# A change to a kernel

A Trainium2 kernel in raw Bass. Each change is traced through the code before it is run; then its result is given, and at the end why.

## The inputs

From the reference program:

~~~python
kernel_name = 'mk_seq_postln_d1_jaxref_r8_7f47a7'
~~~

The reference program's inputs, by name, type and shape:

~~~text
L0_attn_x_BSE: float32 [4, 1024, 128]
L0_attn_w_q: float32 [128, 16, 64]
L0_attn_w_k: float32 [128, 16, 64]
L0_attn_w_v: float32 [128, 16, 64]
L0_attn_w_o: float32 [128, 16, 64]
L0_ffn_W_exp: float32 [128, 512]
L0_ffn_b_exp: float32 [512]
L0_ffn_up_weights: float32 [9, 256, 2, 2]
L0_ffn_up_bias: float32 [512]
L0_ffn_down_weights: float32 [9, 256, 2, 2]
L0_ffn_W_con: float32 [512, 128]
L0_ffn_b_con: float32 [128]
L0_ffn_down_bias: float32 [128]
~~~

## The kernel

This version passes the check below. Parts that the changes do not touch are left out, as marked.

~~~python
from contextlib import ExitStack
import concourse.bass as bass
from concourse import mybir
from concourse.alu_op_type import AluOpType as ALU
ACT = mybir.ActivationFunctionType
F32 = mybir.dt.float32
F32R = mybir.dt.float32r
AX_X = mybir.AxisListType.X
P = 128
B, S, D = 4, 1024, 128
H, K = 16, 64
PAIRS = H // 2
UNITS = B * PAIRS
TILES = S // P
CH = 512
CHUNKS = S // CH
TPC = CH // P
HID = 512
HT = HID // P
STAGES = 9
BLOCK_STAGES = 7
# ... lines 22 to 26 left out
START = [max(0, kt * P - qc * CH) for qc, kt in STEPS]
# ... lines 28 to 33 left out
FIRST_OF = [min(s for s in range(NS) if STEPS[s][0] == qc) for qc in range(CHUNKS)]
# ... lines 35 to 42 left out
assert sorted(s % NS for ss in PV_AFTER.values() for s in ss) == list(range(NS))
# ... lines 44 to 47 left out
MAXES += [("max", ((h, qt, part),)) for qt in range(TPC, TILES) for part in range(2) for h in range(2)
# ... lines 49 to 51 left out
FILL[0] = [[], [], [("proj", 1, 0)]]
FILL[1] = [[], [("proj", 0, 1), ("proj", 1, 1)], [("norm", 1)] + MAXES[0:1]]
# ... lines 54 to 61 left out
FILL[10] = [[("mt",)], [("proj", 0, 0)], []]
# ... lines 63 to 66 left out
FILLERS = [(s, place, f) for s in range(NS) for place in range(3) for f in FILL[s][place]]
EARLY = ("proj", 0, 0)
LAST_PROJ = ("proj", 1, 1)
assert sum(f[0] == "max" for _, _, f in FILLERS) == len(MAXES)
STAGE_UNIT = [1 + 5 * n // 3 for n in range(2 * STAGES + 1)]
COMPOSE = {}
for n in range(2 * STAGES):
    for part in range(3):
        unit = STAGE_UNIT[n] + (part == 2 and STAGE_UNIT[n + 1] > STAGE_UNIT[n] + 1)
        COMPOSE.setdefault((unit, COMPOSE_AFTER[0 if unit > STAGE_UNIT[n] else part]), []).append(3 * n + part)
assert all(len(ops) == 1 for ops in COMPOSE.values()) and max(unit for unit, _ in COMPOSE) < UNITS
# ... lines 78 to 83 stand in the diff
X1_AT = {("x1", g): (UNITS - 1, g + 2 + 4 * (g > 2), 2) for g in range(EARLY_GROUPS)} | {("w2", 0): (UNITS - 1, 11, 2)}
NORMALISE_AT = {t: ((t // TILES + 1) * PAIRS + 3 + t % TILES, 10) for t in range((B - 2) * TILES)}
NORMALISE_AT |= {t: ((B - 1) * PAIRS + 3 + t % TILES // 2, 9 + t % 2) for t in range((B - 2) * TILES, (B - 1) * TILES)}
DEVIATION_AT = {(b + 1) * PAIRS + 2: b for b in range(B - 1)}
OUT_BACK = {0: 1, 1: 2}
def unit_fillers(u):
    b, n = u // PAIRS, u % PAIRS
    rows = []
    for s, place, f in FILLERS:
        if f[0] == "norm":
            missing = u < 1
        elif f == EARLY:
            missing = u + 2 >= UNITS
        elif f[0] == "v":
            missing = u + 1 >= UNITS
        else:
            missing = u + 1 >= UNITS
        if not missing:
            rows.append(LAST_NORM_AT + (f,) if f[0] == "norm" and u == UNITS - 1 else (s, place, f))
# ... lines 103 to 109 stand in the diff
SCHEDULE, NUMBER, n = [], {}, len(PREFETCH)
for u in range(UNITS):
    SCHEDULE.append([])
    for s, place, f in unit_fillers(u):
        SCHEDULE[u].append((s, place, f, n))
        NUMBER[u, f] = n
        n += 1
NUMBER |= {(-1 - (i == len(PREFETCH) - 1) * 0, f): i for i, f in enumerate(PREFETCH[:-1])}
NUMBER |= {(-2, EARLY): 0, (-1, EARLY): len(PREFETCH) - 1}
LAST_NORM, LAST_OUT = n, n + 1
def fillers_at(u, s, place):
    return [(f, n) for at, p, f, n in SCHEDULE[u] if (at, p) == (s, place)]
NSC = 2
assert 2 * NS % NSC == 0 and LAST_PROJ in PREFETCH
def butterfly_op(eng, y, sides, w, stage, rows, part):
# ... lines 125 to 127 left out
    terms = [w[:, :, :, :, i] if rows else w[:, :, :, i, :] for i in range(2)]
# ... lines 129 to 132 left out
    if part == 2:
        return eng.tensor_tensor(pairs, sides[0], sides[1], ALU.add)
    src = pairs[:, :, :, part:part + 1].broadcast_to([y.shape[0], width // 2 // s, s, 2])
    return eng.tensor_tensor(sides[part], src, terms[part], ALU.mult)
def post_norm_layer(nc, x, w_q, w_k, w_v, w_o, W_exp, b_exp, up_w, up_b, down_w, W_con, b_con, down_b, out):
    ctx = ExitStack()
    with ctx:
        def sb(name, shape, dt=F32):
            return ctx.enter_context(nc.sbuf_tensor(name, shape, dt))
        def sem(name):
            return ctx.enter_context(nc.semaphore(name))
        X = sb("X", [P, B * TILES, D])
        XTH = sb("XTH", [P, 2 * S], F32R)
        XTL = sb("XTL", [P, 2 * S], F32R)
        WQKV = sb("WQKV", [P, 3, H * K])
        WOT = sb("WOT", [P, PAIRS, D])
        OT = sb("OT", [P, 3, CHUNKS, CH])
        QH = sb("QH", [P, 2, 2, S], F32R)
        QL = sb("QL", [P, 2, 2, S], F32R)
        KHL = sb("KHL", [P, 2, 2, S], F32R)
        KH1 = sb("KH1", [P, 2, 2, S], F32R)
        PR = sb("PR", [P, PRING, 2, CH])
        SUM = sb("SUM", [P, 3, 2, CH])
# ... lines 156 to 159 left out
        CMASK = sb("CMASK", [P, CH])
        IDN = sb("IDN", [P, P])
        ONES = sb("ONES", [P, K])
        R0 = sb("R0", [P, CH])
        R = sb("R", [P, CHUNKS, CH])
        RCOL = sb("RCOL", [P, 2, 4 * CH // P])
        RROW = nc.dram_tensor("RROW", [2, CHUNKS * CH], F32, kind="Internal").ap()
        MP = sb("MP", [P, 2 * TILES, 2])
        NEGM = sb("NEGM", [P, P])
        NROW = sb("NROW", [2 * TILES, P], F32R)
        MV = sb("MV", [P, B * TILES, 2])
        BS = sb("BS", [P, TPC, 6])
        RSTD = sb("RSTD", [P, B * TILES])
        HALF = sb("HALF", [P, B * TILES])
        W1 = sb("W1", [P, HID])
        SW = sb("SW", [P, 2 * HID])
        W2 = sb("W2", [P, HT, D])
        BC = sb("BC", [P, D])
        BIAS1 = sb("BIAS1", [P, HT])
        ot_flat = OT[:, :, :, :].rearrange("p a q c -> p (a q c)")
# ... lines 180 to 201 stand in the diff
        rows_set, ones_rows_set, bc_made = sem("rows_set"), sem("ones_rows_set"), sem("bc_made")
        idn_set = sem("idn_set")
        pool_passed, dve_passed = sem("pool_passed"), sem("dve_passed")
        pool_self, dve_self = sem("pool_self"), sem("dve_self")
        laid_made, laid_copied, xt_hi = sem("laid_made"), sem("laid_copied"), sem("xt_hi")
        half_set, eps_added = sem("half_set"), sem("eps_added")
        brow_made, rstd_made, w2_made, w2_copied = sem("brow_made"), sem("rstd_made"), sem("w2_made"), sem("w2_copied")
        weights_hi, weights_lo = sem("weights_hi"), sem("weights_lo")
        v_weights_hi, v_weights_lo = sem("v_weights_hi"), sem("v_weights_lo")
        work_ready = sem("work_ready")
        work_free = [sem(f"work_free{i}") for i in range(NWORK)]
        qk_hi = sem("qk_hi")
        dup_landed = [sem("dup_landed0"), sem("dup_landed1")]
        sums_out, sums_landed, recip_made = sem("sums_out"), sem("sums_landed"), sem("recip_made")
        recip_landed, inverse_landed = sem("recip_landed"), sem("inverse_landed")
        negm_made, nrow_made, m_landed = sem("negm_made"), sem("nrow_made"), sem("m_landed")
        scores_ready, exp_done, mask_done = sem("scores_ready"), sem("exp_done"), sem("mask_done")
        pv_done, add_done, o_free = sem("pv_done"), sem("add_done"), sem("o_free")
        h1_added, stats_made = sem("h1_added"), sem("stats_made")
        x1_made, x1t_made, x1t_copied = sem("x1_made"), sem("x1t_made"), sem("x1t_copied")
# ... lines 222 to 232 stand in the diff
        x_tiles = x.rearrange("b (t p) d -> p (b t) d", p=P)
        out_tiles = out.rearrange("b (t p) d -> p (b t) d", p=P)
        def tokens_of(u):
            return u // PAIRS % 2 * S
        def v_units(u):
            return (u + 1, 4, 0) if u % 2 else (u, 2, TPC)
        def values(u, kt):
            return VLO[:, u % 4, kt, :] if kt < TPC else VHI[:, u % 2, kt - TPC, :]
        def keys_of(part, qt):
            lo = part * CH
            return lo, min(CH, (qt + 1) * P - lo)
        def ones_sums(unit, qc):
            return SUM[:, (unit * CHUNKS + qc) % 3, :, :]
        def attended(pair, qc):
            return OT[:, pair % 3, qc, :]
        def prob(unit, s, n=None):
            qc, kt = STEPS[s]
            n = CH - START[s] if n is None else n
            return PR[:, (unit * NS + s) % PRING, :, 0:n]
# ... lines 252 to 266 stand in the diff
            for st in range(STAGES):
                w = up_w[st:st + 1].rearrange("s k i o -> s (k i o)")
                if st < BLOCK_STAGES:
# ... lines 270 to 276 stand in the diff
                for c in range(CHUNKS):
                    cols = slice(c * CH, (c + 1) * CH)
                    sp.wait_ge(qk_hi, (unit * 2 * CHUNKS + (2 * c + 1)))
                    for h, src, dst in ((0, A, Bh), (1, Bh, A)):
                        sp.dma_start(QH[dst, par, h, cols].bitcast(F32), QH[src, par, h, cols].bitcast(F32))\
                            .then_inc(dup_landed[c], 16)
                    sp.wait_ge(qk_hi, (unit * 2 * CHUNKS + (2 * c + 2)))
                    for h, half in ((0, A), (1, Bh)):
                        sp.dma_start(KH1[half, par, h, cols].bitcast(F32), KHL[half, par, h, cols].bitcast(F32))\
                            .then_inc(dup_landed[c], 16)
            def rows(unit):
                par = unit % 2
                sp.wait_ge(nrow_made, (unit + 1))
                for h in range(2):
                    row = K if h == 0 else 0
                    dst = QL[row:row + 1, par, h, :].rearrange("a (t c) -> a t c", t=TILES)
                    sp.dma_start(dst.bitcast(F32), NROW[h * TILES:(h + 1) * TILES, :].bitcast(F32)).then_inc(m_landed, 16)
            def inverses(unit):
                sp.wait_ge(sums_out, unit + 1)
                sp.dma_start(RCOL[:, 0, :], R0[0:P:P // 4, :].rearrange("a (p e) -> a p e", p=P // 4)).then_inc(sums_landed, 16)
                sp.wait_ge(recip_made, unit + 1)
                sp.wait_ge(o_free, unit * CHUNKS + O_CREDIT)
                sp.dma_start(RROW.rearrange("h (p e) -> (h p) e", p=K), RCOL[:, 1, :]).then_inc(recip_landed, 16)
                sp.wait_ge(recip_landed, unit * 16 + 16)
                for h in range(2):
                    sp.dma_start(R[h * K:(h + 1) * K, :, :].rearrange("p q c -> p (q c)"),
# ... lines 303 to 318 stand in the diff
                    rows(u + 1)
                for n in range(2 * STAGES):
                    if STAGE_UNIT[n] - 1 == u:
                        stage_weights(n)
            inverses(UNITS - 1)
            sp.wait_ge(m_landed, 32 * UNITS)
            for c in range(CHUNKS):
                sp.wait_ge(dup_landed[c], 64 * UNITS)
            for g in range(B * CHUNKS):
                sp.wait_ge(out_made, (g + 1) * TPC)
                sp.dma_start(out_tiles[:, g * TPC:(g + 1) * TPC, :],
                             X[:, g * TPC:(g + 1) * TPC, :]).then_inc(out_stored, 16)
            sp.wait_ge(out_stored, 16 * B * CHUNKS)
        @block.gpsimd
        def _(pool):
            nc.gpsimd.memset(IDN[:], 0.0).then_inc(pool_self, 1)
            nc.gpsimd.memset(CMASK[:], 0.0).then_inc(pool_self, 1)
            pool.wait_ge(pool_self, 1)
            nc.gpsimd.affine_select(out=IDN[:], in_=IDN[:], compare_op=ALU.not_equal, fill=1.0, base=0,
                                    pattern=[[-1, P]], channel_multiplier=1).then_inc(idn_set, 1)
            pool.wait_ge(pool_self, 2)
            nc.gpsimd.affine_select(out=CMASK[:, CH - P:], in_=CMASK[:, CH - P:], compare_op=ALU.is_ge, fill=LOWEST,
                                    base=0, pattern=[[-1, P]], channel_multiplier=1).then_inc(consts_set, 1)
            nc.gpsimd.memset(ONES[:], 1.0).then_inc(consts_set, 1)
            nc.gpsimd.memset(HALF[:], -0.5).then_inc(half_set, 1)
            pool.wait_ge(half_set, 1)
            nc.gpsimd.memset(KH1[K:P, :, 0, :].bitcast(F32), 1.0).then_inc(ones_rows_set, 1)
            pool.wait_ge(ones_rows_set, 1)
            nc.gpsimd.memset(KH1[0:K, :, 1, :].bitcast(F32), 1.0).then_inc(ones_rows_set, 1)
            pool.wait_ge(ones_rows_set, 2)
            pool.sem_inc(add_done, ADD_CREDIT)
            pool_n = 2
            pool.wait_ge(in_b, 32)
            pool.wait_ge(in_rows, 16 * STAGES)
            for st in range(STAGES):
                y, scratch, w = (BLOCKS, block_scratch, inner_w[st]) if st < BLOCK_STAGES else \
                    (BROW, row_scratch, outer_w[st - BLOCK_STAGES])
                if st == BLOCK_STAGES:
                    pool.sem_inc(blocks_done, 1)
                    pool.wait_ge(brow_in, 16)
# ... lines 359 to 363 left out
            nc.gpsimd.tensor_tensor(BROW[:, :], BROW[:, :], up_b_row, ALU.add).then_inc(brow_made, 1)
            fill = nc.gpsimd.to_reg(0.0)
            def mask(unit, s):
# ... lines 367 to 369 left out
                pool.sem_inc(pool_passed, 1)
# ... lines 371 to 373 left out
            def add(unit, s):
# ... lines 375 to 382 left out
                if kt > 1:
                    pool.wait_ge(add_done, (unit * (NA) + (adds_until(s) + ADD_CREDIT)))
                    nc.gpsimd.tensor_tensor(total, total, prob(unit, s), ALU.add).then_inc(add_done, 1)
# ... lines 386 to 388 left out
                first = prob(unit, FIRST_OF[qc])
                if START[s]:
                    pool.sem_inc(pool_passed, 1)
                    nc.gpsimd.tensor_copy(ones_sums(unit, qc)[:, :, 0:START[s]], first[:, :, 0:START[s]]).then_inc(add_done, 1)
                nc.gpsimd.tensor_tensor(total, first[:, :, START[s]:], prob(unit, s), ALU.add).then_inc(add_done, 1)
            def compose(n):
                st, part = n // 3, n % 3
# ... lines 396 to 402 stand in the diff
                    pool.wait_ge(composed, n)
                y, stage = (W1[:, :], st) if st < STAGES else (w2t, 2 * STAGES - 1 - st)
                butterfly_op(nc.gpsimd, y, None, SW[:, :], stage, st < STAGES, part).then_inc(composed, 1)
            deviations = [0]
            def deviation(lo, hi):
                rs = RSTD[:, lo:hi]
                nc.gpsimd.tensor_scalar(rs, MV[:, lo:hi, 1], EPS, None, ALU.add).then_inc(eps_added, 1)
                deviations[0] += 1
                pool.wait_ge(eps_added, deviations[0])
                nc.gpsimd.tensor_tensor(rs, rs, HALF[:, 0:hi - lo], ALU.pow).then_inc(rstd_made, 1)
            for u in range(UNITS):
                if u in DEVIATION_AT:
                    b = DEVIATION_AT[u]
                    pool.wait_ge(stats_made, (b + 1) * TILES)
                    deviation(b * TILES, (b + 1) * TILES)
                for s in range(NS):
                    mask(u, s)
                    if s > 0:
                        add(u, s - 1)
                    for n in COMPOSE.get((u, s), []):
                        compose(n)
                add(u, NS - 1)
            pool.wait_ge(stats_made, B * TILES)
            deviation((B - 1) * TILES, B * TILES)
            for g in range(B * CHUNKS):
                pool.wait_ge(x1_made, (g + 1) * TPC)
                pool.wait_ge(stats_made, (B * CHUNKS + g + 1) * TPC)
                deviation(g * TPC, (g + 1) * TPC)
# ... lines 431 to 450 stand in the diff
                lay(n)
            def take_work(at):
                if at >= NWORK:
                    pe.wait_ge(work_free[at % NWORK], at // NWORK)
                return WORK[at % NWORK]
            def evacuated(at):
                pe.wait_ge(work_free[at % NWORK], (at // NWORK + 1))
            def filler(u, f, at):
                w = take_work(at)
                if f[0] == "proj":
# ... lines 461 to 464 left out
                    cols = slice(tokens_of(unit) + c * CH, tokens_of(unit) + (c + 1) * CH)
                    nc.tensor.matmul(w[:, :], WST[:, 0, n, :], XTH[:, cols], start=True, stop=False)
                    nc.tensor.matmul(w[:, :], WST[:, 1, n, :], XTH[:, cols], start=False, stop=False)
                    t = nc.tensor.matmul(w[:, :], WST[:, 0, n, :], XTL[:, cols], start=False, stop=True)
                elif f[0] == "v":
# ... lines 470 to 472 left out
                    for i in range(2):
                        lo = tokens_of(unit) + (tile + 2 * f[1] + i) * P
                        out = w[:, i * 2 * P:(i + 1) * 2 * P]
                        nc.tensor.matmul(out, XTH[:, lo:lo + P], WSV[:, 0, :], start=True, stop=False)
                        nc.tensor.matmul(out, XTH[:, lo:lo + P], WSV[:, 1, :], start=False, stop=False)
                        t = nc.tensor.matmul(out, XTL[:, lo:lo + P], WSV[:, 0, :], start=False, stop=True)
                elif f[0] == "max":
                    pieces = f[1]
                    unit, nxt = u + 1, (u + 1) % 2
                    for c in range(CHUNKS):
                        if f == MAXES[c * CHUNK0_MAXES]:
                            evacuated(NUMBER[u - (c == 0), ("proj", 0, c)])
                            evacuated(NUMBER[u, ("proj", 1, c)])
                            pe.wait_ge(dup_landed[c], (unit + 1) * 64)
                    at_col = 0
                    for h, qt, part in pieces:
                        lo, n = keys_of(part, qt)
                        t = nc.tensor.matmul(w[:, at_col:at_col + n], QH[:, nxt, h, qt * P:(qt + 1) * P],
                                             KHL[:, nxt, h, lo:lo + n], start=True, stop=True)
                        at_col += n
                elif f[0] == "mt":
# ... lines 494 to 499 stand in the diff
                    _, qc, last = f
                    pe.wait_ge(o_free, last * CHUNKS + qc + 1 + O_CREDIT)
                    for k in range(TPC):
                        for pair in (last - 1, last):
                            t = nc.tensor.matmul(w[:, k * P:(k + 1) * P], attended(pair, qc)[:, k * P:(k + 1) * P],
                                                 WOT[:, pair % PAIRS, :], start=pair < last, stop=pair == last)
                elif f[0] == "x1":
# ... lines 507 to 512 stand in the diff
                        t = nc.tensor.transpose(w[:, i * P:(i + 1) * P], w2t[:, i * P:(i + 1) * P], IDN[:])
                else:
                    norm(w, u - 1)
                    return
                t.then_inc(work_ready, 1)
            def norm(w, unit):
                pe.wait_ge(add_done, (unit + 1) * NA + ADD_CREDIT)
                M = P // 4
                for h in range(2):
                    for qc in range(CHUNKS):
                        at_row = (h * CHUNKS + qc) * M
                        t = nc.tensor.matmul(w[at_row:at_row + M, :], ONES[:, 0:M], ones_sums(unit, qc)[:, h, :],
                                             start=True, stop=True)
                t.then_inc(work_ready, 1)
            def scores(unit, s):
                qc, kt = STEPS[s]
                par = unit % 2
                q0, n = qc * CH + START[s], CH - START[s]
                for h in range(2):
                    use = 2 * s + h
                    dst = SC[use % NSC][:, 0:n]
# ... lines 534 to 542 left out
            def fill(u, s, place):
                for f, n in fillers_at(u, s, place):
                    filler(u, f, n)
            def pv(unit, s):
                qc, kt = STEPS[s]
                n = CH - START[s]
# ... lines 549 to 555 left out
                for h in range(2):
                    t = nc.tensor.matmul(O[qc][h * K:(h + 1) * K, START[s]:], values(unit, kt)[:, h * K:(h + 1) * K],
                                         p[:, h, :], start=kt == 0, stop=s == LAST_OF[qc])
                t.then_inc(pv_done, 1)
            def window(u):
                for s in range(NS):
                    scores(u, s)
                    fill(u, s, BEHIND)
                    for ps in PV_AFTER.get(s, []):
                        if ps >= 0:
                            pv(u, ps)
# ... lines 567 to 586 stand in the diff
                pv(UNITS - 1, s)
            norm(take_work(LAST_NORM), UNITS - 1)
            pe.wait_ge(exp_done, UNITS * 2 * NS + EXP_CREDIT)
            def transpose_x1(g):
                for i in range(TPC):
                    pe.wait_ge(x1_made, g * TPC + i + 1)
                    t = nc.tensor.transpose(O[g % 2][:, i * P:(i + 1) * P], X[:, g * TPC + i, :], IDN[:])
                t.then_inc(x1t_made, 1)
            def up(g):
                pe.wait_ge(x1t_copied, g + 1)
                for t_ in range(HT):
                    if g == 0 and t_ >= 2:
                        evacuated(LAST_NORM - 3 + t_)
                    if g > 0:
                        pe.wait_ge(gelu_done, (g - 1) * HT + t_ + 1)
                    nc.tensor.matmul(hid_banks[t_], W1[:, t_ * P:(t_ + 1) * P], x1T[g % EARLY_GROUPS], start=True,
                                     stop=True).then_inc(hid_ready, 1)
            def down(g):
                pe.wait_ge(gelu_done, (g + 1) * HT)
                if g < 2:
                    evacuated(LAST_OUT + g)
                    evacuated(NUMBER[UNITS - 1, ("w2", 0)])
                else:
                    pe.wait_ge(h2_made, g - 1)
                for i in range(TPC):
                    for t_ in range(HT):
                        t = nc.tensor.matmul(y_banks[g % 2][:, i * P:(i + 1) * P], G[g % (DOWN_LAG + 1)][:, t_, i * P:(i + 1) * P],
                                             W2[:, t_, :], start=t_ == 0, stop=t_ == HT - 1)
# ... lines 615 to 619 left out
            for g in range(DOWN_LAG, B * CHUNKS):
                up(g)
                down(g - DOWN_LAG)
                if EARLY_GROUPS <= g + 2 < B * CHUNKS:
                    transpose_x1(g + 2)
            for g in range(B * CHUNKS - DOWN_LAG, B * CHUNKS):
                down(g)
        @block.scalar
        def _(act):
            def hi(dst, src):
                return nc.scalar.activation(dst, src, ACT.Copy)
            def stage_weights(unit):
                col = unit % PAIRS * P
                hi(WST[:, 0, :, :], WQKV[:, 0:2, col:col + P]).then_inc(weights_hi, 1)
            def stage_v_weights(unit):
                col = unit % PAIRS * P
                hi(WSV[:, 0, :], WQKV[:, 2, col:col + 2 * P]).then_inc(v_weights_hi, 1)
# ... lines 637 to 651 stand in the diff
                    _, n, c = f
                    nxt = (u + 1 + (f == EARLY)) % 2
                    cols = slice(c * CH, (c + 1) * CH)
                    T = QH if n == 0 else KHL
                    hi(T[0:K, nxt, 0, cols], w[0:K, :])
                    hi(T[K:P, nxt, 1, cols], w[K:P, :]).then_inc(qk_hi, 1)
                elif f[0] == "v":
# ... lines 659 to 663 left out
                    hi(dst, w[:, :].rearrange("p (t u k) -> p t u k", t=2, u=2)).then_inc(free, 1)
                elif f[0] == "lay":
                    lo = f[1] % 2 * S + f[2] * 2 * P
                    hi(XTH[:, lo:lo + 2 * P], w[:, 0:2 * P]).then_inc(xt_hi, 1)
                else:
# ... lines 669 to 671 left out
                    act.sem_inc(free, 1)
            def exp(unit, s, h):
                qc, kt = STEPS[s]
                n, use = CH - START[s], 2 * s + h
                act.wait_ge(scores_ready, (unit * (2 * NS) + (use + 1)))
                if h == 0:
                    before, back = (s - PRING, 0) if s >= PRING else (s - PRING + NS, -NA)
                    act.wait_ge(pv_done, (unit * (NS) + (s + 1 - PRING + PV_CREDIT)))
                    act.wait_ge(add_done, (unit * (NA) + (adds_reading(before) + back + ADD_CREDIT)))
                nc.scalar.activation(prob(unit, s)[:, h, :], SC[use % NSC][:, 0:n], ACT.Exp,
# ... lines 682 to 696 stand in the diff
                    exp(u, s, 0)
                    for place in range(3):
                        for f, n in fillers_at(u, s, place):
                            evacuate(u, f, n)
                            if f != LAST_PROJ or u + 2 < UNITS:
                                staged(u, f)
                        if place == BETWEEN:
                            exp(u, s, 1)
            evacuate(UNITS, ("norm", 1), LAST_NORM)
            for g in range(B * CHUNKS):
                for t_ in range(HT):
                    act.wait_ge(hid_ready, g * HT + t_ + 1)
                    if t_ == 0 and g > DOWN_LAG:
                        act.wait_ge(y_ready, g - DOWN_LAG)
                    nc.scalar.activation(G[g % (DOWN_LAG + 1)][:, t_, :], hid_banks[t_], ACT.Gelu,
                                         bias=BIAS1[:, t_:t_ + 1]).then_inc(gelu_done, 1)
        @block.vector
        def _(dve):
            links = [0]
            def link(op):
                links[0] += 1
                op.then_inc(dve_self, 1)
                dve.wait_ge(dve_self, links[0])
            def lo(dst, src, hi_part):
                return nc.vector.tensor_tensor(dst, src, hi_part.bitcast(F32), ALU.subtract)
            nc.vector.memset(QL[K:P, :, 0, :].bitcast(F32), 0.0)
            nc.vector.memset(QL[0:K, :, 1, :].bitcast(F32), 0.0)
# ... lines 724 to 745 stand in the diff
                lo(WST[:, 1, :, :], WQKV[:, 0:2, col:col + P], WST[:, 0, :, :]).then_inc(weights_lo, 1)
            def stage_v_low(unit):
                col = unit % PAIRS * P
# ... lines 749 to 755 stand in the diff
                w = WORK[at % NWORK]
                free = work_free[at % NWORK]
                if f[0] == "proj":
                    _, n, c = f
                    unit = u + 1 + (f == EARLY)
                    nxt = unit % 2
                    done = {(0, 0): 1, (1, 0): 2, (0, 1): 3, (1, 1): 4}[(n, c)]
                    dve.wait_ge(qk_hi, unit * 4 + done)
                    cols = slice(c * CH, (c + 1) * CH)
                    A, Bh = slice(0, K), slice(K, P)
                    if n == 0:
                        lo(QL[A, nxt, 0, cols], w[A, :], QH[A, nxt, 0, cols])
                        op = lo(QL[Bh, nxt, 1, cols], w[Bh, :], QH[Bh, nxt, 1, cols])
                    else:
                        lo(KHL[Bh, nxt, 0, cols], w[A, :], KHL[A, nxt, 0, cols])
                        op = lo(KHL[A, nxt, 1, cols], w[Bh, :], KHL[Bh, nxt, 1, cols])
                    op.then_inc(free, 1)
                elif f[0] == "max":
                    pieces = f[1]
                    dve.wait_ge(work_ready, at + 1)
                    at_col = 0
                    for h, qt, part in pieces:
                        _, n = keys_of(part, qt)
                        cell = MP[:, h * TILES + qt, part:part + 1]
                        cols = w[:, at_col:at_col + n]
                        at_col += n
                        if (part + 1) * TPC > qt:
                            op = nc.vector.tensor_tensor_reduce(cols, cols, CMASK[:, CH - n:], 1.0, LOWEST,
                                                                ALU.add, ALU.max, cell)
                        else:
                            op = nc.vector.tensor_reduce(cell, cols, AX_X, ALU.max)
                    op.then_inc(free, 1)
                    if f == MAXES[-1]:
                        dve.wait_ge(free, at // NWORK + 1)
                        nc.vector.tensor_reduce(NEGM[:, 0:2 * TILES], MP[:, :, :], AX_X, ALU.max,
                                                negate=True).then_inc(negm_made, 1)
                elif f[0] == "mt":
                    dve.wait_ge(work_ready, at + 1)
                    if u >= 0:
                        dve.wait_ge(m_landed, (u + 1) * 32)
                    nc.vector.tensor_copy(NROW[:, :], w[0:2 * TILES, 0:P]).then_inc(nrow_made, 1)
# ... lines 797 to 803 stand in the diff
                    _, qc, last = f
                    first = last // PAIRS * TILES + qc * TPC
                    dve.wait_ge(work_ready, at + 1)
                    xs = X[:, first:first + TPC, :]
                    nc.vector.tensor_tensor(xs, w[:, :].rearrange("p (t d) -> p t d", t=TPC), xs, ALU.add).then_inc(free, 1)
                    if last % PAIRS < PAIRS - 1:
                        return
                    dve.wait_ge(free, at // NWORK + 1)
                    for t in range(first, first + TPC):
                        nc.vector.bn_stats(BS[:, t - first, :], X[:, t, :]).then_inc(h1_added, 1)
                    dve.wait_ge(h1_added, first + TPC)
                    for t in range(first, first + TPC):
                        nc.vector.bn_aggr(MV[:, t, :], BS[:, t - first, :]).then_inc(stats_made, 1)
                elif f[0] == "x1":
                    g = f[1]
                    dve.wait_ge(work_ready, at + 1)
                    nc.vector.tensor_copy(x1T[g], w[:, :]).then_inc(x1t_copied, 1)
# ... lines 821 to 826 stand in the diff
            def add_bc(g):
                xs = X[:, g * TPC:(g + 1) * TPC, :]
                bc = BC[:, :].rearrange("p (a d) -> p a d", a=1).broadcast_to([P, TPC, D])
                link(nc.vector.tensor_tensor(xs, xs, bc, ALU.add))
            def normalise_tile(t, done):
                nc.vector.tensor_scalar(X[:, t, :], X[:, t, :], MV[:, t, 0:1], RSTD[:, t:t + 1],
                                        ALU.subtract, ALU.mult).then_inc(done, 1)
# ... lines 834 to 839 left out
            def scale(unit):
                dve.wait_ge(inverse_landed, unit * 32 + 32)
                for qc in range(CHUNKS):
                    nc.vector.tensor_tensor(attended(unit, qc), O[qc][:, :], R[:, qc, :], ALU.mult).then_inc(o_free, 1)
            def window(u):
                for s in range(NS):
                    for at, _, f, n in SCHEDULE[u]:
                        if at != s:
# ... lines 848 to 856 left out
                    if s == (SCALE_AFTER if u < UNITS - 1 else LAST_SCALE) and u > 0:
                        scale(u - 1)
                    for t, when in NORMALISE_AT.items():
                        if when == (u, s):
                            dve.wait_ge(rstd_made, t // TILES + 1)
                            normalise_tile(t, x1_made)
            dve.wait_ge(consts_set, 1)
# ... lines 864 to 883 stand in the diff
            scale(UNITS - 1)
            for qc in range(CHUNKS):
                consume(UNITS + qc, ("out", qc, UNITS - 1), LAST_OUT + qc)
            def residual(g):
                dve.wait_ge(y_ready, g + 1)
                xs = X[:, g * TPC:(g + 1) * TPC, :]
                nc.vector.tensor_tensor(xs, y_banks[g % 2][:, :].rearrange("p (t d) -> p t d", t=TPC), xs,
                                        ALU.add).then_inc(h2_made, 1)
                dve.wait_ge(h2_made, g + 1)
                for i in range(TPC):
                    nc.vector.bn_stats(BS[:, i, :], X[:, g * TPC + i, :]).then_inc(h1_added, 1)
                dve.wait_ge(h1_added, (B * CHUNKS + g + 1) * TPC)
                for i in range(TPC):
                    nc.vector.bn_aggr(MV[:, g * TPC + i, :], BS[:, i, :]).then_inc(stats_made, 1)
            def result(g):
                dve.wait_ge(rstd_made, B + g + 1)
                normalise(g, out_made)
            dve.wait_ge(rstd_made, B)
            for g in range(EARLY_GROUPS, B * CHUNKS):
                normalise(g, x1_made)
            for g in range(B * CHUNKS):
# ... lines 905 to 907 left out
                if g + EARLY_GROUPS < B * CHUNKS:
                    copy_x1t(g + EARLY_GROUPS)
            result(B * CHUNKS - 1)
# ... lines 911 to 913 left out
_OUTS = [((B, S, D), "float32")]
def kernel(**inputs):
# ... lines 916 to 925 left out
    for i, (shape, dtype) in enumerate(_OUTS):
# ... lines 927 to 932 left out
~~~

## The check

Each version is built for the chip and then run in the instruction-level simulator with its race detector on. The run must end, and the outputs must be finite and agree with the reference within bounds. A version can fail by a data race, a semaphore race, a deadlock, NaN or inf, wrong values, a read of memory that it has not written, or a refusal by the build. The simulator fills memory that was never written with NaN and refuses most reads of bytes that still belong to an earlier tile.

## Change 1, to the kernel above

~~~diff
--- before.py
+++ after.py
@@ -78,6 +78,7 @@
 NWORK = 4
 LAY_UNITS = TILES // 2
 LAY_AT = (8, 2)
+ONCE_AT = {("wo", 0): (3, 2), ("wo", 1): (6, 2), ("bias", 0): (9, 2), ("con", 0): (10, 2)}
 EARLY_GROUPS = 2 * (B - 1)
 LAST_NORM_AT = (1, 1)
 LAST_SCALE = 4
@@ -103,7 +104,9 @@
     if u >= 2:
         rows.append(OUT_AT[u % 2] + (("out", u % 2, u - OUT_BACK[u % 2]),))
     rows += [(s, place, f) for f, (unit, s, place) in X1_AT.items() if unit == u]
-    if 0 < b < B - 1 and n < LAY_UNITS:
+    if u == 0:
+        rows += [(s, place, f) for f, (s, place) in ONCE_AT.items()]
+    if b < B - 1 and n < LAY_UNITS:
         rows.append(LAY_AT + (("lay", b + 1, n),))
     return sorted(rows, key=lambda row: row[:2])
 PREFETCH = [("proj", 0, 0), ("v", 0), ("proj", 1, 0), ("proj", 0, 1), ("v", 1), ("proj", 1, 1)] + MAXES + [("mt",), ("proj", 0, 0)]
@@ -180,22 +183,23 @@
         inner_w = [ot_flat[0:HT, st * 2 * P:(st + 1) * 2 * P] for st in range(BLOCK_STAGES)]
         BLOCKS = R[0:HT, 0, 0:P]
         w_raw = PR[:, :, :, :].rearrange("p a h c -> p (a h c)")
-        wo_nat = w_raw[:, 0:1024]
-        wcon_nat = w_raw[:, 1024:1536].rearrange("p (t d) -> p t d", t=HT)
-        up_b_row = w_raw[0:1, 2048:2048 + HID]
-        outer_w = [w_raw[0:1, 3072 + i * S:3072 + (i + 1) * S] for i in range(STAGES - BLOCK_STAGES)]
+        wo_nat = ot_flat[:, BLOCK_STAGES * 2 * P:BLOCK_STAGES * 2 * P + PAIRS * P]
+        wcon_nat = R[:, 1, :].rearrange("p (t d) -> p t d", t=HT)
         fly = SUM[:, :, :, :].rearrange("p a h c -> p (a h c)")
         block_scratch, row_scratch = fly[0:HT, 0:2 * P], fly[0:1, 0:2 * HID]
-        down_row = w_raw[:, 2560:2560 + D]
+        outer_w = [fly[0:1, (1 + i) * 2 * CH:(2 + i) * 2 * CH] for i in range(STAGES - BLOCK_STAGES)]
+        down_row = SW[:, 0:D]
         BROW = R0[0:1, :]
         w2t = W2[:, :, :].rearrange("p t d -> p (t d)")
+        up_b_row = w2t[0:1, :]
         x1T = [WQKV[:, g // 2, g % 2 * CH:(g % 2 + 1) * CH] for g in range(EARLY_GROUPS)]
         G = [w_raw[:, i * HT * CH:(i + 1) * HT * CH].rearrange("p (t c) -> p t c", t=HT) for i in range(DOWN_LAG + 1)]
         SC = [ctx.enter_context(nc.psum_tensor(f"SC{i}", [P, CH], F32)) for i in range(NSC)]
         O = [ctx.enter_context(nc.psum_tensor(f"O{i}", [P, CH], F32)) for i in range(2)]
         WORK = [ctx.enter_context(nc.psum_tensor(f"WORK{i}", [P, CH], F32)) for i in range(NWORK)]
-        in_x, in_w = [sem("in_x0"), sem("in_x1")], sem("in_w")
+        in_x, in_w, in_first = [sem(f"in_x{i}") for i in range(B + 1)], sem("in_w"), sem("in_first")
         in_exp, in_wo, in_con, in_b, in_bc = sem("in_exp"), sem("in_wo"), sem("in_con"), sem("in_b"), sem("in_bc")
+        con_copied = sem("con_copied")
         in_rows, blocks_done, brow_in = sem("in_rows"), sem("blocks_done"), sem("brow_in")
         stage_in, composed = sem("stage_in"), sem("composed")
         consts_set = sem("consts_set")
@@ -222,11 +226,7 @@
         hid_ready, gelu_done, y_ready, h2_made = sem("hid_ready"), sem("gelu_done"), sem("y_ready"), sem("h2_made")
         out_made, out_stored = sem("out_made"), sem("out_stored")
         EXP_CREDIT, PV_CREDIT, ADD_CREDIT, O_CREDIT = NSC, PRING, PRING + 2, 2
-        LAY = [("x", g) for g in range(2 * CHUNKS)] + [("wo", g) for g in range(CHUNKS)] + [("con", 0)]
-        def lays_after(n):
-            return [CHUNKS + (n - 8) // 2] if n >= 8 and n % 2 == 0 and CHUNKS + (n - 8) // 2 < len(LAY) else []
-        assert CHUNKS + (len(PREFETCH) - 9) // 2 >= len(LAY)
-        lay_banks = [SC[0][:, :], SC[1][:, :], O[0][:, :], O[1][:, :]]
+        lay_banks = [SC[0][:, :], SC[1][:, :]]
         hid_banks = [SC[0][:, :], SC[1][:, :], WORK[(LAST_NORM - 1) % NWORK][:, :],
                      WORK[LAST_NORM % NWORK][:, :]]
         y_banks = [WORK[LAST_OUT % NWORK], WORK[(LAST_OUT + 1) % NWORK]]
@@ -252,15 +252,19 @@
         block = ctx.enter_context(nc.Block())
         @block.sync
         def _(sp):
-            sp.dma_start(X[:, 0:TILES, :], x_tiles[:, 0:TILES, :]).then_inc(in_x[0], 16)
-            for n, w in enumerate((w_q, w_k, w_v)):
-                sp.dma_start(WQKV[:, n, :], w.rearrange("e h k -> e (h k)")).then_inc(in_w, 16)
+            sp.dma_start(X[:, 0:TPC, :], x_tiles[:, 0:TPC, :]).then_inc(in_x[0], 16)
+            weights = [w.rearrange("e h k -> e (h k)") for w in (w_q, w_k, w_v)]
+            first = [P, P, 2 * P]
+            for n, w in enumerate(weights):
+                sp.dma_start(WQKV[:, n, 0:first[n]], w[:, 0:first[n]]).then_inc(in_first, 16)
+            sp.dma_start(X[:, TPC:TILES, :], x_tiles[:, TPC:TILES, :]).then_inc(in_x[1], 16)
             sp.dma_start(BLOCKS, b_exp.rearrange("(a n) -> a n", a=HT)).then_inc(in_b, 16)
             sp.dma_start(up_b_row, up_b.rearrange("(a n) -> a n", a=1)).then_inc(in_b, 16)
-            sp.dma_start(W1[:, :], W_exp).then_inc(in_exp, 16)
             def stage_weights(n):
                 if n > 0:
                     sp.wait_ge(composed, 3 * n)
+                else:
+                    sp.wait_ge(bc_made, 1)
                 w, st = (up_w, n) if n < STAGES else (down_w, 2 * STAGES - 1 - n)
                 src = w[st:st + 1].rearrange("a k i o -> a (k i o)").broadcast_to([P, 2 * HID])
                 sp.dma_start(SW[:, :], src).then_inc(stage_in, 16)
@@ -270,7 +274,8 @@
                     sp.dma_start(inner_w[st], w.rearrange("s (a n) -> (s a) n", a=HT)).then_inc(in_rows, 16)
                 else:
                     sp.dma_start(outer_w[st - BLOCK_STAGES], w).then_inc(in_rows, 16)
-            sp.dma_start(X[:, TILES:, :], x_tiles[:, TILES:, :]).then_inc(in_x[1], 16)
+            for n, w in enumerate(weights):
+                sp.dma_start(WQKV[:, n, first[n]:], w[:, first[n]:]).then_inc(in_w, 16)
             def copies(unit):
                 par = unit % 2
                 A, Bh = slice(0, K), slice(K, P)
@@ -303,16 +308,21 @@
                                  RROW[h:h + 1, :].broadcast_to([K, CHUNKS * CH])).then_inc(inverse_landed, 16)
             copies(0)
             sp.sem_inc(sums_landed, 16)
-            sp.wait_ge(blocks_done, 1)
-            sp.dma_start(BROW, BLOCKS).then_inc(brow_in, 16)
             sp.dma_start(wo_nat, w_o.rearrange("e h k -> e (h k)")).then_inc(in_wo, 16)
             sp.dma_start(wcon_nat, W_con.rearrange("(t p) d -> p t d", p=P)).then_inc(in_con, 16)
             sp.dma_start(BC[:, :], b_con.rearrange("(a n) -> a n", a=1).broadcast_to([P, D])).then_inc(in_bc, 16)
             sp.dma_start(down_row, down_b.rearrange("(a n) -> a n", a=1).broadcast_to([P, D])).then_inc(in_bc, 16)
+            sp.wait_ge(blocks_done, 1)
+            sp.dma_start(BROW, BLOCKS).then_inc(brow_in, 16)
+            sp.dma_start(W1[:, :], W_exp).then_inc(in_exp, 16)
+            sp.dma_start(X[:, TILES:2 * TILES, :], x_tiles[:, TILES:2 * TILES, :]).then_inc(in_x[2], 16)
             rows(0)
             for u in range(UNITS):
                 if u + 1 < UNITS:
                     copies(u + 1)
+                if u < 2:
+                    sp.dma_start(X[:, (u + 2) * TILES:(u + 3) * TILES, :],
+                                 x_tiles[:, (u + 2) * TILES:(u + 3) * TILES, :]).then_inc(in_x[u + 3], 16)
                 if u > 0:
                     inverses(u - 1)
                 if u + 1 < UNITS:
@@ -396,7 +406,7 @@
                 if n == 0:
                     pool.wait_ge(in_exp, 16)
                 if n == 3 * STAGES:
-                    pool.wait_ge(laid_copied, len(LAY))
+                    pool.wait_ge(con_copied, 1)
                 if part == 0:
                     pool.wait_ge(stage_in, 16 * (st + 1))
                 if n > 0 and part != 1:
@@ -431,20 +441,9 @@
         @block.tensor
         def _(pe):
             def lay(n):
-                what, g = LAY[n]
-                if what == "x":
-                    pe.wait_ge(in_x[g >= CHUNKS], 16)
-                    tiles = [X[:, g * TPC + i, :] for i in range(TPC)]
-                elif what == "wo":
-                    pe.wait_ge(in_wo, 16)
-                    tiles = [wo_nat[:, (g * TPC + i) * P:(g * TPC + i + 1) * P] for i in range(TPC)]
-                else:
-                    pe.wait_ge(in_con, 16)
-                    tiles = [wcon_nat[:, i, :] for i in range(HT)]
-                if n >= 4:
-                    pe.wait_ge(laid_copied, n - 3)
-                for i, tile in enumerate(tiles):
-                    t = nc.tensor.transpose(lay_banks[n % 4][:, i * P:(i + 1) * P], tile, IDN[:])
+                pe.wait_ge(in_x[n], 16)
+                for i in range(TPC):
+                    t = nc.tensor.transpose(lay_banks[n][:, i * P:(i + 1) * P], X[:, n * TPC + i, :], IDN[:])
                 t.then_inc(laid_made, 1)
             pe.wait_ge(idn_set, 1)
             for n in range(CHUNKS):
@@ -494,6 +493,7 @@
                     pe.wait_ge(negm_made, u + 2)
                     t = nc.tensor.transpose(w[:, 0:P], NEGM[:, :], IDN[:])
                 elif f[0] == "lay":
+                    pe.wait_ge(in_x[f[1] + 1], 16)
                     for i in range(2):
                         t = nc.tensor.transpose(w[:, i * P:(i + 1) * P], X[:, f[1] * TILES + 2 * f[2] + i, :], IDN[:])
                 elif f[0] == "out":
@@ -507,6 +507,19 @@
                     pe.wait_ge(x1_made, (f[1] + 1) * TPC)
                     for i in range(TPC):
                         t = nc.tensor.transpose(w[:, i * P:(i + 1) * P], X[:, f[1] * TPC + i, :], IDN[:])
+                elif f[0] == "wo":
+                    pe.wait_ge(in_wo, 16)
+                    for i in range(TPC):
+                        pr = f[1] * TPC + i
+                        t = nc.tensor.transpose(w[:, i * P:(i + 1) * P], wo_nat[:, pr * P:(pr + 1) * P], IDN[:])
+                elif f[0] == "con":
+                    pe.wait_ge(in_con, 16)
+                    for i in range(HT):
+                        t = nc.tensor.transpose(w[:, i * P:(i + 1) * P], wcon_nat[:, i, :], IDN[:])
+                elif f[0] == "bias":
+                    pe.wait_ge(brow_made, 1)
+                    for i in range(HT):
+                        t = nc.tensor.matmul(w[:, i:i + 1], BROW[:, i * P:(i + 1) * P], ONES[0:1, 0:1], start=True, stop=True)
                 elif f[0] == "w2":
                     pe.wait_ge(composed, 6 * STAGES)
                     for i in range(HT):
@@ -567,20 +580,13 @@
                         elif u > 0:
                             pv(u - 1, NS + ps)
                     fill(u, s, LATE)
-            pe.wait_ge(laid_copied, CHUNKS)
+            pe.wait_ge(consts_set, 2)
+            pe.wait_ge(ones_rows_set, 2)
             for n, f in enumerate(PREFETCH):
+                for c in range(CHUNKS):
+                    if f in (("proj", 0, c), ("v", c)):
+                        pe.wait_ge(laid_copied, c + 1)
                 filler(-2 if n == 0 else -1, f, n)
-                for job in lays_after(n):
-                    lay(job)
-            pe.wait_ge(consts_set, 2)
-            pe.wait_ge(brow_made, 1)
-            pe.wait_ge(laid_copied, len(LAY) - 3)
-            for i in range(HT):
-                t = nc.tensor.matmul(lay_banks[len(LAY) % 4][:, i:i + 1], BROW[:, i * P:(i + 1) * P], ONES[0:1, 0:1],
-                                     start=True, stop=True)
-            t.then_inc(laid_made, 1)
-            pe.wait_ge(ones_rows_set, 2)
-            pe.wait_ge(laid_copied, len(LAY) + 1)
             for u in range(UNITS):
                 window(u)
             for s in PV_LEFT:
@@ -637,15 +643,15 @@
             nc.scalar.preload_act_table_set("natural_log_exp_and_others")
             def lay(n):
                 act.wait_ge(laid_made, n + 1)
-                hi(XTH[:, n * CH:(n + 1) * CH], lay_banks[n % 4]).then_inc(xt_hi, 1)
-            for n in range(CHUNKS):
-                lay(n)
-            act.wait_ge(in_w, 48)
+                hi(XTH[:, n * CH:(n + 1) * CH], lay_banks[n]).then_inc(xt_hi, 1)
+            act.wait_ge(in_first, 48)
             stage_weights(0)
+            lay(0)
             stage_v_weights(0)
+            lay(1)
             def evacuate(u, f, at):
                 w, free = WORK[at % NWORK], work_free[at % NWORK]
-                if f[0] in ("max", "mt", "out", "x1", "w2"):
+                if f[0] in ("max", "mt", "out", "x1", "w2", "wo", "con", "bias"):
                     return
                 act.wait_ge(work_ready, at + 1)
                 if f[0] == "proj":
@@ -682,15 +688,14 @@
                                      scale=K ** -0.5).then_inc(exp_done, 1)
             def staged(u, f):
                 if f == LAST_PROJ:
+                    if u < 0:
+                        act.wait_ge(in_w, 48)
                     stage_weights(u + 2)
                 if f == ("v", 1) and u % 2 == 0 and u + 2 < UNITS:
                     stage_v_weights(u + 2)
             act.wait_ge(rows_set, 1)
             for n, f in enumerate(PREFETCH):
                 evacuate(-2 if n == 0 else -1, f, n)
-                for job in lays_after(n):
-                    if LAY[job][0] == "x":
-                        lay(job)
                 staged(-1, f)
             for u in range(UNITS):
                 for s in range(NS):
@@ -724,22 +729,8 @@
             nc.vector.memset(NEGM[:], 0.0)
             nc.vector.memset(MP[:], LOWEST).then_inc(rows_set, 1)
             def lay(n):
-                what, g = LAY[n]
-                bank = lay_banks[n % 4]
-                if what == "x":
-                    dve.wait_ge(xt_hi, n + 1)
-                    op = lo(XTL[:, g * CH:(g + 1) * CH], bank, XTH[:, g * CH:(g + 1) * CH])
-                else:
-                    dve.wait_ge(laid_made, n + 1)
-                    if what == "wo":
-                        op = nc.vector.tensor_copy(WOT[:, g * TPC:(g + 1) * TPC, :],
-                                                   bank.rearrange("p (t d) -> p t d", t=TPC))
-                    else:
-                        op = nc.vector.tensor_copy(w2t, bank)
-                op.then_inc(laid_copied, 1)
-            for n in range(CHUNKS):
-                lay(n)
-            dve.wait_ge(in_w, 48)
+                dve.wait_ge(xt_hi, n + 1)
+                lo(XTL[:, n * CH:(n + 1) * CH], lay_banks[n], XTH[:, n * CH:(n + 1) * CH]).then_inc(laid_copied, 1)
             def stage_low(unit):
                 col = unit % PAIRS * P
                 dve.wait_ge(weights_hi, unit + 1)
@@ -749,7 +740,9 @@
                 dve.wait_ge(v_weights_hi, unit // 2 + 1)
                 lo(WSV[:, 1, :], WQKV[:, 2, col:col + 2 * P], WSV[:, 0, :]).then_inc(v_weights_lo, 1)
             stage_low(0)
+            lay(0)
             stage_v_low(0)
+            lay(1)
             for cr, n in ((exp_done, EXP_CREDIT), (pv_done, PV_CREDIT), (o_free, O_CREDIT)):
                 dve.sem_inc(cr, n)
             def consume(u, f, at):
@@ -797,7 +790,7 @@
                     dve.wait_ge(nrow_made, u + 2)
                     dve.sem_inc(free, 1)
                 elif f[0] == "lay":
-                    dve.wait_ge(xt_hi, 2 * CHUNKS + (f[1] - 2) * LAY_UNITS + f[2] + 1)
+                    dve.wait_ge(xt_hi, CHUNKS + (f[1] - 1) * LAY_UNITS + f[2] + 1)
                     at_tok = f[1] % 2 * S + f[2] * 2 * P
                     lo(XTL[:, at_tok:at_tok + 2 * P], w[:, 0:2 * P], XTH[:, at_tok:at_tok + 2 * P]).then_inc(free, 1)
                 elif f[0] == "out":
@@ -821,6 +814,21 @@
                     dve.wait_ge(x1t_copied, g + 1)
                     dve.sem_inc(free, 1)
                     add_bc(g)
+                elif f[0] == "wo":
+                    dve.wait_ge(work_ready, at + 1)
+                    nc.vector.tensor_copy(WOT[:, f[1] * TPC:(f[1] + 1) * TPC, :],
+                                          w[:, :].rearrange("p (t d) -> p t d", t=TPC)).then_inc(free, 1)
+                elif f[0] == "con":
+                    dve.wait_ge(work_ready, at + 1)
+                    nc.vector.tensor_copy(w2t, w[:, :]).then_inc(con_copied, 1)
+                    dve.wait_ge(con_copied, 1)
+                    dve.sem_inc(free, 1)
+                elif f[0] == "bias":
+                    dve.wait_ge(in_bc, 32)
+                    nc.vector.tensor_tensor(BC[:, :], BC[:, :], down_row, ALU.add).then_inc(bc_made, 1)
+                    dve.wait_ge(work_ready, at + 1)
+                    nc.vector.tensor_copy(BIAS1[:, :], w[:, 0:HT]).then_inc(free, 1)
+                    dve.wait_ge(bc_made, 1)
                 elif f[0] == "w2":
                     dve.wait_ge(work_ready, at + 1)
                     nc.vector.tensor_copy(w2t, w[:, :]).then_inc(free, 1)
@@ -864,20 +872,13 @@
             for n, f in enumerate(PREFETCH):
                 if f[0] != "v":
                     consume(-2 if n == 0 else -1, f, n)
-                for job in lays_after(n):
-                    lay(job)
                 if f == LAST_PROJ:
                     stage_low(1)
-            dve.wait_ge(in_bc, 32)
-            nc.vector.tensor_tensor(BC[:, :], BC[:, :], down_row, ALU.add).then_inc(bc_made, 1)
-            dve.wait_ge(laid_made, len(LAY) + 1)
-            nc.vector.tensor_copy(BIAS1[:, :], lay_banks[len(LAY) % 4][:, 0:HT]).then_inc(laid_copied, 1)
             def copy_x1t(g):
                 dve.wait_ge(x1t_made, g - EARLY_GROUPS + 1)
                 dve.wait_ge(hid_ready, (g - EARLY_GROUPS + 1) * HT)
                 nc.vector.tensor_copy(x1T[g % EARLY_GROUPS], O[g % 2][:, :]).then_inc(x1t_copied, 1)
                 add_bc(g)
-            dve.wait_ge(bc_made, 1)
             for u in range(UNITS):
                 window(u)
             recip(UNITS - 1)
~~~

### Trace

1. The diff, hunk by hunk.
- `ONCE_AT` puts `wo` 0, `wo` 1, `bias`, `con` at s = 3, 6, 9, 10 LATE in unit 0. `lay` rows also appear for b = 0.
- Scratch aliases move: `wo_nat` into OT, `wcon_nat` into R, `outer_w` into SUM, `down_row` into SW, `up_b_row` into W2.
- `in_x` becomes five semaphores. `in_first` and `con_copied` are new.
- `LAY` and `lays_after` go, and `lay_banks` shrinks to SC0 and SC1.
- SP: split X and WQKV loads, a `bc_made` wait in `stage_weights(0)`, later W1 and X loads.
- Pool: `con_copied` replaces the `laid_copied` total.
- PE: simple `lay`, three new filler kinds, new waits before PREFETCH.
- ACT and DVE: new lay and weight order, a new `xt_hi` base, new consumers. BC and BIAS1 work moves into unit 0.

2. Are the counts of `work_ready` and `work_free` kept? Each new PE branch reaches `t.then_inc(work_ready, 1)` once. ACT's `evacuate` returns for all new kinds. DVE gives one `free` each: `wo` on the copy, `bias` on the BIAS1 copy, `con` by `dve.sem_inc(free, 1)` behind `dve.wait_ge(con_copied, 1)`. There are eight extra work numbers (4 once, plus lays in units 0 to 3), and 8 % 4 = 0. `LAST_NORM` and `LAST_OUT` are derived from n, so their banks stay distinct. Counts agree.

3. X loads. `lay(0)` waits `in_x[0]` for tiles 0..3, and `lay(1)` waits `in_x[1]` for tiles 4..7. Filler `("lay", 1, k)` waits `in_x[2]` for tiles 8..15. Batches 2 and 3 wait `in_x[3]` and `in_x[4]`, which SP increments at u = 0 and u = 1 through `in_x[u + 3]`. The last index is 4 in a list of 5. Later DVE writes of X follow PE transposes that have waited on these semaphores, through `work_ready`. Each batch has its producer.

4. `xt_hi` sums. The initial lays give 2. `("lay",1,0)` waits 2 + 0 + 0 + 1 = 3, `("lay",1,3)` waits 6, `("lay",2,0)` waits 7, and `("lay",3,3)` waits 14. ACT increments in the same order. Batch 1 goes to token slot 1, finished in unit 3, while its first projection (EARLY for unit 8) is in unit 6. By then PE has reused the banks and so waited for DVE's `free`.

5. Do the prefetch matmuls see XTH and XTL? `("proj",0,0)` and `("v",0)` wait `laid_copied` 1; `("proj",0,1)` and `("v",1)` wait 2. `("proj",1,c)` follows in each case. DVE increments only after `xt_hi`, so both halves are covered. The same wait for 2 also covers SC0 and SC1 before `scores(0, ...)`, even though DVE's `exp_done` credit may fire before `lo` completes. O banks are no longer lay banks.

6. Weights. `first` is 128, 128, 256 columns. `stage_weights(0)` reads 0:128 of q and k; `stage_v_weights(0)` reads 0:256 of v. Both follow `in_first` 48. The remainder is first read by `stage_weights(1)`, behind `act.wait_ge(in_w, 48)` at u = -1. DVE lost its own `in_w` wait, but `stage_low(0)` waits `weights_hi` 1, `stage_low(1)` sits behind count 2 and `stage_v_low` waits `v_weights_hi`, each from ACT after its DMA wait. In `staged(-1, ("v",1))`, u % 2 is 1, so it reads nothing early. The removed wait is covered.

7. `wo_nat` occupies `ot_flat` columns 1792..2815 and `inner_w` ends at 1792, so they are disjoint. `scale(0)` writes 0..1023 in unit 1; `scale(1)` writes 1024..2047 in unit 2. DVE has by then consumed both `wo` fillers in unit 0 after `work_ready`. WOT is first read by an `out` filler at u = 2, after bank reuse. Ordered.

8. `wcon_nat` is R[:, 1, :]; BLOCKS is R[0:4, 0, 0:128]. The first overwrite is `inverses(0)`, behind `recip_made` 1, which DVE gives for unit 0's sums after unit 1's norm, later than the `con` copy. The BLOCKS read by DMA ended at pool's `brow_in` wait, hence before its adds and the norm. Both reads precede the overwrite.

9. `outer_w` takes fly row 0, columns 1024..2047 and 2048..3071, exactly filling 3072, while `row_scratch` takes 0..1023. Pool waits `in_rows` 144 before reading. Pool's `add` overwrites SUM only later in its program, behind the butterfly's own waits. The butterfly's own chain of waits is left out, unchanged.

10. `up_b_row` is W2 row 0. Could the `con` copy to `w2t` pass pool's read? PE's `bias` at s = 9 waits `brow_made` 1, DVE waits its `work_ready`, and `con` follows at s = 10. That closes the suspicion. Pool composes W2 only at n = 27, unit 16, after `con_copied`.

11. `down_row` in SW: DVE waits `in_bc` 32, adds, and increments `bc_made`. SP's `stage_weights(0)` waits `bc_made` before overwriting SW. `STAGE_UNIT[0]` is 1, so SP reaches that at u = 0 behind `rows(1)`, itself after `mt` at s = 10; DVE's `bias` is at s = 9. SP's hold is met by work that needs no later SP load. BROW in R0 is read by PE in unit 0 and first overwritten through the norm in unit 1, later in PE order.

12. Is there a cycle at start? SP `copies(0)` needs `qk_hi` from PREFETCH, which needs `in_x[0]`, `in_x[1]` and `in_first`, all issued earlier. Pool's opening memsets need no DMA, so PE's `consts_set` 2 and `ones_rows_set` 2 are reachable. Pool reaches `blocks_done` on `in_b` and `in_rows`, both issued before `copies(0)`. SP then issues `brow_in`, W1 and batch 1, needed by PE only at s = 8 and 9. W1 waits `in_exp` in unit 1. No cycle appears.

13. Operands. Transposes write 128 columns each of one 512-column fp32 bank. The four bias matmuls each start afresh in their own column; by the PSUM page of the Trainium skill a later start clears bits, not data, and nothing accumulates. DVE has at most one PSUM input in each new operation. PR now holds no startup data, so exp in unit 0 meets nothing there.

14. Forecast: no fault was found on the printed lines. The riskiest new access is the `con` copy over `up_b_row` in W2, closed by `pe.wait_ge(brow_made, 1)` in `bias` followed by DVE's wait on `work_ready`; next is SW, closed by `sp.wait_ge(bc_made, 1)`. The omitted lines in the projection filler are the residue of doubt. A pass is expected.

Verdict before the run: it passes the check (chance of passing: 87 in 100).

### Result

The version passed the check. It also gave the right result on a Trainium2 chip.

## Why change 1 passed

A near version deadlocked:

~~~text
DeadlockException: Deadlock detected!
simulate(): machine quiescent with 5 timeline(s) still parked — deadlock:
  Core 0: DVE waits for an instruction of its own.
  Core 0: DVE is stuck at I-13320 (EventSemaphore, just before kernel.py:726): bc_made (Sem121) is 0 and must be >= 1. DVE I-13387 (TensorTensor, kernel.py:828) would add 1, but comes 53 instructions after this wait, on the same engine.
  Core 0: PL is stuck at I-951 (EventSemaphore, just before kernel.py:382): exp_done (Sem157) is 6 and must be >= 8. ACT I-10134 (Activation, kernel.py:687) would add 1, but comes 1 instruction after I-10133, where ACT is stuck; 763 more instructions would add to it.
[cut]
~~~

From that version to this one:

~~~diff
--- before.py
+++ after.py
@@ -829,4 +829,5 @@
                     dve.wait_ge(work_ready, at + 1)
                     nc.vector.tensor_copy(BIAS1[:, :], w[:, 0:HT]).then_inc(free, 1)
+                    dve.wait_ge(bc_made, 1)
                 elif f[0] == "w2":
                     dve.wait_ge(work_ready, at + 1)
@@ -879,5 +880,4 @@
                 nc.vector.tensor_copy(x1T[g % EARLY_GROUPS], O[g % 2][:, :]).then_inc(x1t_copied, 1)
                 add_bc(g)
-            dve.wait_ge(bc_made, 1)
             for u in range(UNITS):
                 window(u)
~~~

The riskiest point is where the only increment of `bc_made` now sits. Change 1 moves the `BC` plus `down_row` addition from before the unit loop into `consume` for `("bias", 0)`, which runs in DVE's `window(0)` at s = 9. DVE used to execute `dve.wait_ge(bc_made, 1)` before `for u in range(UNITS)`. Left there, that wait precedes its own producer on one in-order engine.

The near version did exactly that. DVE is stuck with `bc_made` at 0, and its only named producer, I-13387, comes 53 instructions later on the same engine. Pool's stop at `exp_done` 6 of 8, behind a stuck ACT, is likely downstream: DVE consumes no unit 0 filler.

The passing version deletes the wait before the loop and puts it in the `bias` branch, after the TensorTensor that increments `bc_made` and after the `BIAS1` copy. There the wait still stands ahead of `add_bc`, which later reads `BC` on DVE. The Trainium skill's VectorE page says DRAIN does not make a same-engine read-after-write safe, so a semaphore is wanted.

The deciding rule, from the code and the message: a wait must not stand ahead of its sole increment in one engine's program. SP's `sp.wait_ge(bc_made, 1)` is met because PE and DVE need no later SP load to reach `bias`.

The trace in hindsight. The forecast was right. Step 11 came nearest: it places the DVE addition and its `bc_made` increment in unit 0 and tests SP's wait on it. Step 12 looked for a startup cycle through SP, Pool and PE but never examined DVE's own wait, removed from before the loop and added in `bias`, which is the line the near version shows to decide. Neither step mentions `add_bc` reading `BC`. Recounted: lay waits 3, 6, 7 and 14; `wo_nat` 1792 to 2815; `in_rows` 144; eight extra work numbers. Step 9's butterfly waits, step 11's first overwrite of `R0` and the projection filler rest on left-out lines; the pass shows no fault there.

To carry over. When a semaphore's only increment moves into a later loop on an in-order engine, check every wait on it in that same engine's program, and confirm that each stands after the increment and still before the first read it protects.
